# A change to a kernel

A Trainium2 kernel in raw Bass for eight cores. Each change is traced through the code before it is run; then its result is given, and at the end why.

## The inputs

From the reference program:

~~~python
kernel_name = 'mk_macaron_d1_jaxref_4096_d1529a'
def setup_inputs(seed: int = 0):
    np.random.seed(seed)
    _w = jnp.asarray
    def _L0_attn_setup():
        import jax, jax.numpy as jnp
        import numpy as np
        BH = 32
        BW = 32
        key = jax.random.key(seed)
        k1, k2, k3, k4 = jax.random.split(key, 4)
        B, S, K, N = (2, 2048, 4096, 4096)
        data = jax.random.normal(k1, (B, S, K), dtype=jnp.float32)
        weight = jax.random.normal(k2, (N, K), dtype=jnp.float32) * 0.02
        bias = jax.random.normal(k3, (N,), dtype=jnp.float32) * 0.02
        Nb, Kb = (N // BH, K // BW)
        block_on = jax.random.uniform(k4, (Nb, Kb)) < 0.3
        mask = jnp.repeat(jnp.repeat(block_on, BH, axis=0), BW, axis=1).astype(jnp.int32)
        return {'data': data, 'mask': mask, 'weight': weight, 'bias': bias}
    _L0_attn_in = _L0_attn_setup()
    def _L0_ffn_setup():
        import jax, jax.numpy as jnp
        import numpy as np
        O, G, GS = (4096, 32, 128)
        I = G * GS
        B, S = (2, 2048)
        key = jax.random.key(seed)
        k1, k2, k3, k4, k5 = jax.random.split(key, 5)
        x = jax.random.normal(k1, (B, S, I), dtype=jnp.float32)
        qweight = jax.random.randint(k2, (O, G, GS), 0, 16, dtype=jnp.int32)
        scales = jax.random.uniform(k3, (O, G, 1), dtype=jnp.float32) * 0.05 + 0.001
        scaled_zeros = jax.random.normal(k4, (O, G, 1), dtype=jnp.float32) * 0.05
        bias = jax.random.normal(k5, (O,), dtype=jnp.float32) * 0.02
        return {'x': x, 'qweight': qweight, 'scales': scales, 'scaled_zeros': scaled_zeros, 'bias': bias}
    _L0_ffn_in = _L0_ffn_setup()
    _d = {
        "L0_attn_data": _L0_attn_in["data"],
        "L0_attn_mask": _L0_attn_in["mask"],
        "L0_attn_weight": _L0_attn_in["weight"],
        "L0_attn_bias": _L0_attn_in["bias"],
        "L0_ffn_qweight": _L0_ffn_in["qweight"],
        "L0_ffn_scales": _L0_ffn_in["scales"],
        "L0_ffn_scaled_zeros": _L0_ffn_in["scaled_zeros"],
        "L0_ffn_bias": _L0_ffn_in["bias"],
    }
    _x0 = _d["L0_attn_data"]
    _d["L0_attn_data"] = jax.random.normal(jax.random.fold_in(jax.random.key(seed), 1), (4, 2048, 4096), dtype=_x0.dtype)
    del _x0
    return _d
~~~

## The kernel

This version passes the check below.

~~~python
import ml_dtypes
import numpy as np
from contextlib import ExitStack
import concourse.bass as bass
import concourse.mybir as mybir
from concourse.bass_utils import run_bass_kernel_spmd
F32 = mybir.dt.float32
BF16 = mybir.dt.bfloat16
I16 = mybir.dt.int16
I32 = mybir.dt.int32
I8 = mybir.dt.int8
AF = mybir.ActivationFunctionType
ALU = mybir.AluOpType
AX = mybir.AxisListType
D = 4096
TOK = 1024
EPS = 1e-5
NB = 8
NS = 8
NG = 4
NGRP = 3 * NS * NG
NMASK = 64
WTILES = 256
def w_slot(i):
    return i % 3 if i < 16 else (i - 16) % 6
def w_uses(i):
    return len([k for k in range(i + 1) if w_slot(k) == w_slot(i)])
def w_before(i):
    return max([k for k in range(i) if w_slot(k) == w_slot(i)], default=-1)
def by_act(l, k):
    return k < (2 if l else 1)
def copied_by_act(l, t, k):
    return k >= 2 if l else t < 7
def pieces(l, t, k, which):
    return len([1 for n in range(32 * l + 4 * t + k + 1) if which(n // 32, n // 4 % 8, n % 4)])
def tr_bank(l, t, k):
    if l == 0:
        return 4 + k if t < 4 else t + k % (8 - t)
    return k + t if t < 2 else 4 + k
def tr_before(l, t, k):
    b = tr_bank(l, t, k)
    before = [(u, m) for u in range(t + 1) for m in range(4) if (u, m) < (t, k) and tr_bank(l, u, m) == b]
    return before[-1] if before else None
def tr_last(l, b):
    last = [(u, m) for u in range(8) for m in range(4) if tr_bank(l, u, m) == b]
    return last[-1] if last else None
def build_nc():
    nc = bass.Bass("TRN2", target_bir_lowering=False, dynamic_dma_scratch_size=256)
    x_in = nc.dram_tensor("x_in", [TOK, D], F32, kind="ExternalInput").ap()
    qd = nc.dram_tensor("qd", [NS * NG * 4, 128, 1024], I16, kind="ExternalInput").ap()
    wd = nc.dram_tensor("wd", [WTILES, 128, 512], F32, kind="ExternalInput").ap()
    md = nc.dram_tensor("md", [128, 128 * 256], I32, kind="ExternalInput").ap()
    sd = nc.dram_tensor("sd", [32, D], F32, kind="ExternalInput")
    zd = nc.dram_tensor("zd", [32, D], F32, kind="ExternalInput")
    fb = nc.dram_tensor("fb", [1, D], F32, kind="ExternalInput")
    ab = nc.dram_tensor("ab", [1, D], F32, kind="ExternalInput")
    idn = nc.dram_tensor("idn", [128, 128], BF16, kind="ExternalInput").ap()
    y = nc.dram_tensor("y", [TOK, D], F32, kind="ExternalOutput").ap()
    st = ExitStack()
    E = st.enter_context
    R = E(nc.sbuf_tensor("R", [128, NB * D], F32))
    xnT = E(nc.sbuf_tensor("xnT", [128, NB * D], BF16))
    ring = [E(nc.sbuf_tensor(f"ring{i}", [128, 4096], BF16)) for i in range(2)]
    bias_sb = E(nc.sbuf_tensor("bias_sb", [128, 256], F32))
    stats = E(nc.sbuf_tensor("stats", [128, NB * 48], F32))
    idn_sb = E(nc.sbuf_tensor("idn_sb", [128, 128], BF16))
    bm = E(nc.sbuf_tensor("bm", [128, 128], BF16))
    mv = E(nc.sbuf_tensor("mv", [128, 2 * NB], F32))
    istd = E(nc.sbuf_tensor("istd", [128, NB], F32))
    nmi = E(nc.sbuf_tensor("nmi", [128, NB], F32))
    stU = ExitStack()
    S4 = stU.enter_context(nc.sbuf_tensor("S4", [128, 512], F32))
    zf = stU.enter_context(nc.sbuf_tensor("zf", [128, 512], F32))
    Z4 = stU.enter_context(nc.sbuf_tensor("Z4", [128, 512], BF16))
    bmsum = stU.enter_context(nc.sbuf_tensor("bmsum", [128, 128], F32))
    stU.close()
    wst = [E(nc.sbuf_tensor(f"wst{i}", [128, 512], F32)) for i in range(3)]
    stX = ExitStack()
    xnp = [stX.enter_context(nc.sbuf_tensor(f"xnp{i}", [128, 1024], BF16)) for i in range(3)]
    stX.close()
    stM = ExitStack()
    mk = [stM.enter_context(nc.sbuf_tensor(f"mk{i}", [128, 512], I32)) for i in range(3)]
    stM.close()
    wst += [E(nc.sbuf_tensor(f"wst{i}", [128, 512], F32)) for i in range(3, 6)]
    ps = [E(nc.psum_tensor(f"ps{t}", [128, 512], F32)) for t in range(NB)]
    def sem(name):
        return E(nc.semaphore(name))
    s_x = [[sem(f"x_in{t}_{h}") for h in range(2)] for t in range(NB)]
    s_q = [[sem(f"q_in{r}_{c}") for c in range(4)] for r in range(2)]
    s_S = sem("S_in")
    s_zf = sem("zf_in")
    s_b = sem("bias_in")
    s_m = [sem(f"mask_in{i}") for i in range(3)]
    s_wt = [sem(f"wt_in{i}") for i in range(6)]
    s_id = sem("idn_in")
    s_y = sem("y_out")
    p_acc = sem("pe_slab_of_block")
    p_free = sem("pe_chunk_read")
    p_tr = sem("pe_piece_transposed")
    v_prod = sem("v_q_times_scale")
    v_w = sem("v_chunk_dequantized")
    v_wm = sem("v_tile_masked")
    v_ev = sem("v_accumulated")
    v_te = sem("v_piece_copied")
    v_bn = sem("v_bnstats")
    v_agg = sem("v_aggregated")
    v_eps = sem("v_eps")
    v_rcp = sem("v_reciprocal")
    v_neg = sem("v_negmean")
    v_mr = sem("v_mask_summed")
    v_bm = sem("v_blockmask")
    a_istd = sem("a_istd")
    a_nmi = sem("a_nmi")
    a_xn = sem("a_piece")
    a_te = sem("a_piece_copied")
    a_z = sem("a_zeros")
    g_xn = sem("g_piece")
    g_half = sem("g_bias_halved")
    g_b = sem("g_bias")
    def Rap(t, c, n):
        return R[:, t * D + c:t * D + c + n]
    def chunk(G, c):
        return ring[G % 2][:, 1024 * c:1024 * (c + 1)]
    def dq_no(G):
        return G + 1 if G < 32 else 32 if G < 64 else G - 31
    def z_no(l, s):
        return s + 1 if l == 0 else 9 + s
    def block_done(eng, l, s, t):
        if t == 7:
            eng.wait_ge(p_free, 16 * (8 * l + s + 1))
        else:
            eng.wait_ge(p_acc, 7 * (8 * l + s) + t + 1)
    def copied(eng, l, t, k):
        if copied_by_act(l, t, k):
            eng.wait_ge(a_te, pieces(l, t, k, copied_by_act))
        else:
            eng.wait_ge(v_te, pieces(l, t, k, lambda *a: not copied_by_act(*a)))
    def normalized(eng, l, t, k):
        if by_act(l, k):
            eng.wait_ge(a_xn, pieces(l, t, k, lambda a, b, c: by_act(a, c)))
        else:
            eng.wait_ge(g_xn, pieces(l, t, k, lambda a, b, c: not by_act(a, c)))
    def sync_program(sy):
        def load_scales(l, s):
            if l or s:
                sy.wait_ge(v_w, 4 * dq_no(32 * l + 4 * s - 1))
            if l == 2 and s == 0:
                sy.wait_ge(v_wm, WTILES)
            sy.dma_start(out=S4[:], in_=bass.AP(sd, 512 * s, [[D, 32], [0, 4], [1, 512]])).then_inc(s_S, 16)
        def load_zeros(l, s):
            if l or s:
                sy.wait_ge(a_z, z_no(l, s) - 1)
            if l == 2 and s == 0:
                sy.wait_ge(v_wm, WTILES)
            sy.dma_start(out=zf[:], in_=bass.AP(zd, 512 * s, [[D, 32], [0, 4], [1, 512]])).then_inc(s_zf, 16)
        def load_q(G):
            for c in range(4):
                if G >= 2:
                    sy.wait_ge(p_free, 4 * (G - 2) + c + 1)
                sy.dma_start(out=chunk(G, c).bitcast(I16),
                             in_=qd[4 * (G % 32) + c]).then_inc(s_q[G % 2][c], 16)
        def load_wt(G):
            for i in range(8 * (G - 32), 8 * (G - 32) + 8):
                if i < 3:
                    sy.wait_ge(v_w, 4 * 32)
                    sy.wait_ge(v_bm, 1)
                elif 16 <= i < 22 and w_slot(i) >= 3:
                    sy.wait_ge(p_tr, 64)
                else:
                    sy.wait_ge(v_wm, w_before(i) + 1)
                sy.dma_start(out=wst[w_slot(i)][:], in_=wd[i]).then_inc(s_wt[w_slot(i)], 16)
        def load_bias(l, s, h):
            n = 16 * l + 2 * s + h
            if n:
                sy.wait_ge(g_b, 8 * n)
            b = ab if l == 1 else fb
            sy.dma_start(out=bias_sb[:],
                         in_=bass.AP(b, 512 * s + 256 * h, [[0, 128], [1, 256]])).then_inc(s_b, 16)
        def load_x(t):
            for h in range(2):
                sy.dma_start(out=Rap(t, 2048 * h, 2048),
                             in_=x_in[128 * t:128 * (t + 1), 2048 * h:2048 * (h + 1)]).then_inc(s_x[t][h], 16)
        sy.dma_start(out=idn_sb[:], in_=idn).then_inc(s_id, 16)
        load_scales(0, 0)
        load_zeros(0, 0)
        load_q(0)
        load_x(0)
        load_q(1)
        for t in range(1, NB):
            load_x(t)
        load_bias(0, 0, 0)
        load_zeros(0, 1)
        for G in range(2, NGRP):
            l, s, g = G // 32, (G // 4) % 8, G % 4
            if l != 1 and g == 0:
                load_scales(l, s)
                if l == 2 and s == 0:
                    load_zeros(l, s)
            if l == 1:
                load_wt(G)
            else:
                load_q(G)
            if g % 2 == 0:
                load_bias(l, s, g // 2)
            if l != 1 and g == 1 and s < 7:
                load_zeros(l, s + 1)
    def scalar_program(sc):
        def normalize(l, t):
            n = 8 * l + t + 1
            sc.wait_ge(v_rcp, n)
            sc.activation(istd[:, t:t + 1], mv[:, 2 * t + 1:2 * t + 2], AF.Sqrt).then_inc(a_istd, 1)
            sc.wait_ge(a_istd, n)
            sc.wait_ge(v_neg, n)
            sc.activation(nmi[:, t:t + 1], mv[:, 2 * t:2 * t + 1], AF.Identity,
                          scale=istd[:, t:t + 1]).then_inc(a_nmi, 1)
            sc.wait_ge(a_nmi, n)
            if t == 0 and l == 1:
                sc.wait_ge(v_mr, NMASK)
            if t == 0 and l == 2:
                sc.wait_ge(v_wm, WTILES)
            for k in range(4):
                if not by_act(l, k):
                    continue
                i = 32 * l + 4 * t + k
                if i >= 3:
                    sc.wait_ge(p_tr, i - 2)
                sc.activation(xnp[i % 3][:], Rap(t, 1024 * k, 1024), AF.Identity,
                              scale=istd[:, t:t + 1], bias=nmi[:, t:t + 1]).then_inc(a_xn, 1)
        def copy_transposed(l, t):
            for k in range(4):
                if not copied_by_act(l, t, k):
                    continue
                sc.wait_ge(p_tr, 32 * l + 4 * t + k + 1)
                sc.activation(xnT[:, t * D + 1024 * k:t * D + 1024 * (k + 1)],
                              ps[tr_bank(l, t, k)][:].bitcast(BF16), AF.Identity).then_inc(a_te, 1)
        def cast_zeros(l, s):
            sc.wait_ge(s_zf, 16 * z_no(l, s))
            if s:
                sc.wait_ge(v_w, 4 * dq_no(32 * l + 4 * s - 1))
            sc.activation(Z4[:], zf[:], AF.Identity).then_inc(a_z, 1)
        def load_mask(m):
            if m >= 3:
                sc.wait_ge(v_mr, m - 2)
            else:
                sc.wait_ge(p_tr, 32)
            sc.dma_start(out=mk[m % 3][:], in_=md[:, 512 * m:512 * (m + 1)]).then_inc(s_m[m % 3], 16)
        def store(s, t):
            sc.wait_ge(v_ev, 8 * (16 + s) + t + 1)
            sc.dma_start(out=y[128 * t:128 * (t + 1), 512 * s:512 * (s + 1)],
                         in_=Rap(t, 512 * s, 512)).then_inc(s_y, 16)
        for l in range(3):
            if l != 1:
                cast_zeros(l, 0)
            for t in range(NB):
                normalize(l, t)
                if l == 0:
                    copy_transposed(l, t)
                elif t:
                    copy_transposed(l, t - 1)
            if l:
                copy_transposed(l, 7)
            for s in range(NS):
                if l == 0:
                    for m in range(9 * s - 2 if s else 0, min(9 * s + 7, NMASK)):
                        load_mask(m)
                if l != 1 and s < 7:
                    cast_zeros(l, s + 1)
                if l == 2:
                    for t in range(NB):
                        store(s, t)
        sc.wait_ge(s_y, 16 * NS * NB)
    def gpsimd_program(g):
        def normalize(l, t):
            g.wait_ge(a_nmi, 8 * l + t + 1)
            if t == 0 and l == 1:
                g.wait_ge(v_mr, NMASK)
            if t == 0 and l == 2:
                g.wait_ge(v_wm, WTILES)
            for k in range(4):
                if by_act(l, k):
                    continue
                i = 32 * l + 4 * t + k
                if i >= 3:
                    g.wait_ge(p_tr, i - 2)
                g.tensor_scalar(xnp[i % 3][:], Rap(t, 1024 * k, 1024), istd[:, t:t + 1],
                                nmi[:, t:t + 1], ALU.mult, ALU.add).then_inc(g_xn, 1)
        def add_bias(l, s, h):
            g.wait_ge(s_b, 16 * (16 * l + 2 * s + h + 1))
            if l != 1:
                g.tensor_scalar_mul(bias_sb[:], bias_sb[:], 0.5).then_inc(g_half, 1)
                g.wait_ge(g_half, (16 if l == 2 else 0) + 2 * s + h + 1)
            for t in range(NB):
                if s == 0:
                    normalized(g, l, t, 1 if l else 0)
                    normalized(g, l, t, 3)
                r = Rap(t, 512 * s + 256 * h, 256)
                g.tensor_tensor(r, bias_sb[:], r, ALU.add).then_inc(g_b, 1)
        for l in range(3):
            for t in range(NB):
                normalize(l, t)
            for s in range(NS):
                for h in range(2):
                    add_bias(l, s, h)
    def vector_program(v):
        def dequantize(G, c):
            l, s = G // 32, (G // 4) % 8
            n = 4 * (dq_no(G) - 1) + c
            v.wait_ge(s_q[G % 2][c], 16 * ((dq_no(G) - 1) // 2 + 1))
            v.wait_ge(s_S, 16 * z_no(l, s))
            w = chunk(G, c)
            v.tensor_tensor(w.rearrange("p (a b) -> p a b", a=2),
                            w.bitcast(I16).rearrange("p (a b) -> p a b", a=2),
                            bass.AP(S4, 0, [[512, 128], [0, 2], [1, 512]]), ALU.mult).then_inc(v_prod, 1)
            v.wait_ge(v_prod, n + 1)
            v.wait_ge(a_z, z_no(l, s))
            v.tensor_tensor(w.rearrange("p (a b) -> p a b", a=2),
                            w.rearrange("p (a b) -> p a b", a=2),
                            bass.AP(Z4, 0, [[512, 128], [0, 2], [1, 512]]), ALU.add).then_inc(v_w, 1)
        def mask_weights(G, c):
            v.wait_ge(p_free, 4 * (G - 2) + c + 1)
            for h in range(2):
                i = 8 * (G - 32) + 2 * c + h
                v.wait_ge(s_wt[w_slot(i)], 16 * w_uses(i))
                if i == 0:
                    v.wait_ge(v_bm, 1)
                w = ring[G % 2][:, 1024 * c + 512 * h:1024 * c + 512 * (h + 1)]
                v.tensor_tensor(w.rearrange("p (a b) -> p a b", a=4),
                                wst[w_slot(i)][:].rearrange("p (a b) -> p a b", a=4),
                                bass.AP(bm, 0, [[128, 128], [0, 4], [1, 128]]), ALU.mult).then_inc(v_wm, 1)
        def prepare(G, c):
            if 32 <= G < 64:
                mask_weights(G, c)
            else:
                dequantize(G, c)
        def accumulate(l, s, t):
            block_done(v, l, s, t)
            v.wait_ge(g_b, 16 * (8 * l + s) + 8 + t + 1)
            r = Rap(t, 512 * s, 512)
            if l == 1:
                v.tensor_tensor(r, ps[t][:], r, ALU.add).then_inc(v_ev, 1)
            else:
                v.scalar_tensor_tensor(r, ps[t][:], 0.5, r, ALU.mult, ALU.add).then_inc(v_ev, 1)
        def slab_stats(l, s, t):
            if l:
                v.wait_ge(v_ev, 8 * (8 * (l - 1) + s) + t + 1)
                if s == 0:
                    v.wait_ge(v_agg, 8 * (l - 1) + t + 1)
            else:
                v.wait_ge(s_x[t][s // 4], 16)
            v.bn_stats(stats[:, 48 * t + 6 * s:48 * t + 6 * s + 6], Rap(t, 512 * s, 512)).then_inc(v_bn, 1)
        def finish_stats(l, t, bn):
            n = 8 * l + t + 1
            v.wait_ge(v_bn, bn)
            if l:
                v.wait_ge(a_nmi, n - 8)
            v.bn_aggr(mv[:, 2 * t:2 * t + 2], stats[:, 48 * t:48 * t + 48]).then_inc(v_agg, 1)
            v.wait_ge(v_agg, n)
            v.tensor_scalar_add(mv[:, 2 * t + 1:2 * t + 2], mv[:, 2 * t + 1:2 * t + 2], EPS).then_inc(v_eps, 1)
            v.tensor_scalar_mul(mv[:, 2 * t:2 * t + 1], mv[:, 2 * t:2 * t + 1], -1.0).then_inc(v_neg, 1)
            v.wait_ge(v_eps, n)
            v.reciprocal(mv[:, 2 * t + 1:2 * t + 2], mv[:, 2 * t + 1:2 * t + 2]).then_inc(v_rcp, 1)
        def sum_mask(m):
            v.wait_ge(s_m[m % 3], 16 * (m // 3 + 1))
            v.tensor_reduce(bmsum[:, 2 * m:2 * m + 2], mk[m % 3][:].rearrange("p (a b) -> p a b", a=2),
                            AX.X, ALU.add).then_inc(v_mr, 1)
        def mask_share(s, g):
            first = 9 * s - 5 + (4 if g == 2 else 0)
            return max(first, 0), min(max(first + (5 if g == 2 else 4), 0), NMASK)
        def block_mask():
            v.wait_ge(v_mr, NMASK)
            v.tensor_single_scalar(bm[:], bmsum[:], 0.0, ALU.is_gt).then_inc(v_bm, 1)
        def copy_transposed(l, t):
            for k in range(4):
                if copied_by_act(l, t, k):
                    continue
                v.wait_ge(p_tr, 32 * l + 4 * t + k + 1)
                v.tensor_copy(xnT[:, t * D + 1024 * k:t * D + 1024 * (k + 1)],
                              ps[tr_bank(l, t, k)][:].bitcast(BF16)).then_inc(v_te, 1)
        for c in range(4):
            dequantize(0, c)
        for t in range(NB):
            for s in range(NS):
                slab_stats(0, s, t)
            finish_stats(0, t, 8 * (t + 1))
            if t == 0:
                for c in range(4):
                    dequantize(1, c)
        copy_transposed(0, 7)
        for l in range(3):
            for s in range(NS):
                for g in range(3):
                    G = 32 * l + 4 * s + g
                    for c in range(4):
                        if s and l < 2 and (g == 0 or c % 2 == 0):
                            slab_stats(l + 1, s - 1, c if g == 0 else 2 * g + 2 + c // 2)
                        if s or g:
                            prepare(G + 1, c)
                    if l == 0 and g:
                        for m in range(*mask_share(s, g)):
                            sum_mask(m)
                        if s == 7 and g == 2:
                            block_mask()
                G = 32 * l + 4 * s + 3
                if s < 7:
                    for t in range(NB):
                        accumulate(l, s, t)
                        if t < 4:
                            prepare(G + 1, t)
                elif l < 2:
                    for t in range(NB):
                        accumulate(l, s, t)
                        slab_stats(l + 1, s, t)
                        finish_stats(l + 1, t, 64 * (l + 1) + 56 + t + 1)
                        if 1 <= t < 3:
                            prepare(G + 1, 2 * t - 2)
                            prepare(G + 1, 2 * t - 1)
                        if t in (5, 6):
                            copy_transposed(l + 1, t - 5)
                    for t in range(2, NB):
                        copy_transposed(l + 1, t)
                        if 3 <= t < 5:
                            prepare(G + 2, 2 * t - 6)
                            prepare(G + 2, 2 * t - 5)
                else:
                    for t in range(NB):
                        accumulate(l, s, t)
    def tensor_program(te):
        def weights_ready(G, c):
            if 32 <= G < 64:
                te.wait_ge(v_wm, 8 * (G - 32) + 2 * c + 2)
            else:
                te.wait_ge(v_w, 4 * (dq_no(G) - 1) + c + 1)
        def transpose_piece(l, t, k):
            i = 32 * l + 4 * t + k
            normalized(te, l, t, k)
            b = tr_bank(l, t, k)
            if tr_before(l, t, k):
                copied(te, l, *tr_before(l, t, k))
            elif l:
                te.wait_ge(v_ev, 8 * (8 * l - 1) + b + 1)
            for j in range(8):
                ins = te.matmul(ps[b][:].bitcast(BF16)[:, 128 * j:128 * (j + 1)],
                                xnp[i % 3][:, 128 * j:128 * (j + 1)], idn_sb[:],
                                start=True, stop=True, is_transpose=True)
            ins.then_inc(p_tr, 1)
        def block(G, t, tr=None):
            l, s, g = G // 32, (G // 4) % 8, G % 4
            if g == 0 and G:
                te.wait_ge(v_ev, 8 * (8 * l + s - 1) + t + 1)
            if g == 0 and s == 0:
                for k in range(4):
                    copied(te, l, t, k)
                if tr_last(l, t):
                    copied(te, l, *tr_last(l, t))
            for kk in range(8):
                if t == 0 and kk % 2 == 0:
                    weights_ready(G, kk // 2)
                k = 8 * g + kk
                ins = te.matmul(ps[t][:], xnT[:, t * D + 128 * k:t * D + 128 * (k + 1)],
                                ring[G % 2][:, 512 * kk:512 * (kk + 1)],
                                start=(k == 0), stop=(k == 31))
                if t == 7 and kk % 2 == 1:
                    ins.then_inc(p_free, 1)
                elif k == 31:
                    ins.then_inc(p_acc, 1)
                if tr is not None and kk % 2 == 1:
                    transpose_piece(tr[0], tr[1], kk // 2)
        te.wait_ge(s_id, 16)
        for k in range(4):
            transpose_piece(0, 0, k)
        for t in range(NB):
            block(0, t)
            if t < 7:
                for k in range(4):
                    transpose_piece(0, t + 1, k)
            block(1, t)
        for l in range(3):
            G = 32 * l
            if l:
                for t in range(4):
                    block(G, t, (l, t + 2))
                block(G + 1, 0, (l, 6))
                block(G + 1, 1, (l, 7))
                for gg, t0 in ((1, 2), (0, 4), (1, 4)):
                    for t in range(t0, t0 + 2 if t0 == 2 else NB):
                        block(G + gg, t)
            for G in range(32 * l + 2, 32 * l + 32):
                for t in range(NB):
                    block(G, t, (l + 1, t - 6) if G % 32 == 31 and t >= 6 and l < 2 else None)
    with nc.Block() as blk:
        blk.sync(sync_program)
        blk.scalar(scalar_program)
        blk.gpsimd(gpsimd_program)
        blk.vector(vector_program)
        blk.tensor(tensor_program)
    st.close()
    return nc
_CACHE = {}
def _get_nc():
    if "nc" not in _CACHE:
        _CACHE["nc"] = build_nc()
    return _CACHE["nc"]
def kernel(L0_attn_data, L0_attn_mask, L0_attn_weight, L0_attn_bias,
           L0_ffn_qweight, L0_ffn_scales, L0_ffn_scaled_zeros, L0_ffn_bias):
    def by_position(a):
        n = a.shape[0]
        return np.ascontiguousarray(a.reshape(n, 128, 32).transpose(0, 2, 1).reshape(n, D))
    def tiles(w):
        return w.reshape(128, 8, 4, 128, 32).transpose(1, 4, 3, 2, 0).reshape(8, 32, 128, 512)
    x = by_position(np.asarray(L0_attn_data, dtype=np.float32).reshape(8192, D))
    q = tiles(np.asarray(L0_ffn_qweight).reshape(D, D).astype(np.int16))
    qd = np.ascontiguousarray(q.reshape(8, 16, 2, 128, 512).transpose(0, 1, 3, 2, 4).reshape(128, 128, 1024))
    wd = np.ascontiguousarray(tiles(np.asarray(L0_attn_weight, dtype=np.float32)).reshape(256, 128, 512))
    mask = np.asarray(L0_attn_mask).astype(np.int8).reshape(128, 32, 128, 32)
    md = np.ascontiguousarray(mask.transpose(2, 0, 1, 3)).reshape(128, 128 * 1024).view(np.int32)
    sd = by_position(np.asarray(L0_ffn_scales, dtype=np.float32).reshape(D, 32).T)
    zd = by_position(np.asarray(L0_ffn_scaled_zeros, dtype=np.float32).reshape(D, 32).T)
    fb = by_position(np.asarray(L0_ffn_bias, dtype=np.float32).reshape(1, D))
    ab = by_position(np.asarray(L0_attn_bias, dtype=np.float32).reshape(1, D))
    idn = np.eye(128).astype(ml_dtypes.bfloat16)
    common = {"idn": idn, "qd": qd, "wd": wd, "md": md, "sd": sd, "zd": zd, "fb": fb, "ab": ab}
    in_maps = [dict(common, x_in=np.ascontiguousarray(x[TOK * c:TOK * (c + 1)]))
               for c in range(8)]
    nc = _get_nc()
    res = run_bass_kernel_spmd(nc, in_maps, core_ids=list(range(8)))
    out = np.concatenate([np.asarray(res.results[c]["y"]) for c in range(8)], axis=0)
    out = out.reshape(8192, 32, 128).transpose(0, 2, 1).reshape(4, 2048, D)
    return np.ascontiguousarray(out).astype(np.float32)
~~~

## The check

Each version is built for the chip and then run in the instruction-level simulator with its race detector on. The run must end, and the outputs must be finite and agree with the reference within bounds. A version can fail by a data race, a semaphore race, a deadlock, NaN or inf, wrong values, a read of memory that it has not written, or a refusal by the build. The simulator fills memory that was never written with NaN and refuses most reads of bytes that still belong to an earlier tile.

## Change 1, to the kernel above

~~~diff
--- before.py
+++ after.py
@@ -30,19 +30,27 @@
 def by_act(l, k):
     return k < (2 if l else 1)
 def copied_by_act(l, t, k):
-    return k >= 2 if l else t < 7
+    return k == 1 if l else t < 7
+def by_dma(l, t, k):
+    return l > 0 and k >= 2
+def by_pe(l, t, k):
+    return not by_dma(l, t, k)
+def copied_by_dve(l, t, k):
+    return by_pe(l, t, k) and not copied_by_act(l, t, k)
+def dma_uses(n, slot):
+    return len([m for m in range(n + 1) if m % 3 == slot and by_dma(m // 32, m // 4 % 8, m % 4)])
 def pieces(l, t, k, which):
     return len([1 for n in range(32 * l + 4 * t + k + 1) if which(n // 32, n // 4 % 8, n % 4)])
 def tr_bank(l, t, k):
     if l == 0:
         return 4 + k if t < 4 else t + k % (8 - t)
-    return k + t if t < 2 else 4 + k
+    return 2 * t + k if t < 2 else 4 + k if t in (2, 4) else 6 + k
 def tr_before(l, t, k):
     b = tr_bank(l, t, k)
-    before = [(u, m) for u in range(t + 1) for m in range(4) if (u, m) < (t, k) and tr_bank(l, u, m) == b]
+    before = [(u, m) for u in range(t + 1) for m in range(4) if (u, m) < (t, k) and by_pe(l, u, m) and tr_bank(l, u, m) == b]
     return before[-1] if before else None
 def tr_last(l, b):
-    last = [(u, m) for u in range(8) for m in range(4) if tr_bank(l, u, m) == b]
+    last = [(u, m) for u in range(8) for m in range(4) if by_pe(l, u, m) and tr_bank(l, u, m) == b]
     return last[-1] if last else None
 def build_nc():
     nc = bass.Bass("TRN2", target_bir_lowering=False, dynamic_dma_scratch_size=256)
@@ -93,6 +101,7 @@
     s_m = [sem(f"mask_in{i}") for i in range(3)]
     s_wt = [sem(f"wt_in{i}") for i in range(6)]
     s_id = sem("idn_in")
+    s_xt = [sem(f"xn_transposed{i}") for i in range(3)]
     s_y = sem("y_out")
     p_acc = sem("pe_slab_of_block")
     p_free = sem("pe_chunk_read")
@@ -131,10 +140,19 @@
         else:
             eng.wait_ge(p_acc, 7 * (8 * l + s) + t + 1)
     def copied(eng, l, t, k):
-        if copied_by_act(l, t, k):
+        i = 32 * l + 4 * t + k
+        if by_dma(l, t, k):
+            eng.wait_ge(s_xt[i % 3], 16 * dma_uses(i, i % 3))
+        elif copied_by_act(l, t, k):
             eng.wait_ge(a_te, pieces(l, t, k, copied_by_act))
         else:
-            eng.wait_ge(v_te, pieces(l, t, k, lambda *a: not copied_by_act(*a)))
+            eng.wait_ge(v_te, pieces(l, t, k, copied_by_dve))
+    def left_staging(eng, i):
+        l, t, k = i // 32, i // 4 % 8, i % 4
+        if by_dma(l, t, k):
+            eng.wait_ge(s_xt[i % 3], 16 * dma_uses(i, i % 3))
+        else:
+            eng.wait_ge(p_tr, pieces(l, t, k, by_pe))
     def normalized(eng, l, t, k):
         if by_act(l, k):
             eng.wait_ge(a_xn, pieces(l, t, k, lambda a, b, c: by_act(a, c)))
@@ -159,13 +177,13 @@
                     sy.wait_ge(p_free, 4 * (G - 2) + c + 1)
                 sy.dma_start(out=chunk(G, c).bitcast(I16),
                              in_=qd[4 * (G % 32) + c]).then_inc(s_q[G % 2][c], 16)
-        def load_wt(G):
-            for i in range(8 * (G - 32), 8 * (G - 32) + 8):
+        def load_wt(first, last):
+            for i in range(first, last):
                 if i < 3:
                     sy.wait_ge(v_w, 4 * 32)
                     sy.wait_ge(v_bm, 1)
                 elif 16 <= i < 22 and w_slot(i) >= 3:
-                    sy.wait_ge(p_tr, 64)
+                    left_staging(sy, 61 + (w_slot(i) - 3 - 61) % 3)
                 else:
                     sy.wait_ge(v_wm, w_before(i) + 1)
                 sy.dma_start(out=wst[w_slot(i)][:], in_=wd[i]).then_inc(s_wt[w_slot(i)], 16)
@@ -176,6 +194,12 @@
             b = ab if l == 1 else fb
             sy.dma_start(out=bias_sb[:],
                          in_=bass.AP(b, 512 * s + 256 * h, [[0, 128], [1, 256]])).then_inc(s_b, 16)
+        def transpose_pieces(l, t):
+            for k in range(2, 4):
+                i = 32 * l + 4 * t + k
+                normalized(sy, l, t, k)
+                dst = bass.AP(xnT, t * D + 1024 * k, [[NB * D, 128], [128, 8], [1, 128]])
+                sy.dma_start(out=dst, in_=xnp[i % 3][:], transpose=True).then_inc(s_xt[i % 3], 16)
         def load_x(t):
             for h in range(2):
                 sy.dma_start(out=Rap(t, 2048 * h, 2048),
@@ -196,10 +220,23 @@
                 load_scales(l, s)
                 if l == 2 and s == 0:
                     load_zeros(l, s)
-            if l == 1:
-                load_wt(G)
+            if G % 32 == 1:
+                transpose_pieces(l, 0)
+                transpose_pieces(l, 1)
+            if G == 33:
+                load_wt(8, 11)
+                for t in range(2, 7):
+                    transpose_pieces(l, t)
+                load_wt(11, 13)
+                transpose_pieces(l, 7)
+                load_wt(13, 16)
+            elif l == 1:
+                load_wt(8 * (G - 32), 8 * (G - 32) + 8)
             else:
                 load_q(G)
+            if G == 65:
+                for t in range(2, NB):
+                    transpose_pieces(l, t)
             if g % 2 == 0:
                 load_bias(l, s, g // 2)
             if l != 1 and g == 1 and s < 7:
@@ -223,14 +260,14 @@
                     continue
                 i = 32 * l + 4 * t + k
                 if i >= 3:
-                    sc.wait_ge(p_tr, i - 2)
+                    left_staging(sc, i - 3)
                 sc.activation(xnp[i % 3][:], Rap(t, 1024 * k, 1024), AF.Identity,
                               scale=istd[:, t:t + 1], bias=nmi[:, t:t + 1]).then_inc(a_xn, 1)
         def copy_transposed(l, t):
             for k in range(4):
                 if not copied_by_act(l, t, k):
                     continue
-                sc.wait_ge(p_tr, 32 * l + 4 * t + k + 1)
+                sc.wait_ge(p_tr, pieces(l, t, k, by_pe))
                 sc.activation(xnT[:, t * D + 1024 * k:t * D + 1024 * (k + 1)],
                               ps[tr_bank(l, t, k)][:].bitcast(BF16), AF.Identity).then_inc(a_te, 1)
         def cast_zeros(l, s):
@@ -281,7 +318,7 @@
                     continue
                 i = 32 * l + 4 * t + k
                 if i >= 3:
-                    g.wait_ge(p_tr, i - 2)
+                    left_staging(g, i - 3)
                 g.tensor_scalar(xnp[i % 3][:], Rap(t, 1024 * k, 1024), istd[:, t:t + 1],
                                 nmi[:, t:t + 1], ALU.mult, ALU.add).then_inc(g_xn, 1)
         def add_bias(l, s, h):
@@ -371,9 +408,9 @@
             v.tensor_single_scalar(bm[:], bmsum[:], 0.0, ALU.is_gt).then_inc(v_bm, 1)
         def copy_transposed(l, t):
             for k in range(4):
-                if copied_by_act(l, t, k):
+                if not copied_by_dve(l, t, k):
                     continue
-                v.wait_ge(p_tr, 32 * l + 4 * t + k + 1)
+                v.wait_ge(p_tr, pieces(l, t, k, by_pe))
                 v.tensor_copy(xnT[:, t * D + 1024 * k:t * D + 1024 * (k + 1)],
                               ps[tr_bank(l, t, k)][:].bitcast(BF16)).then_inc(v_te, 1)
         for c in range(4):
@@ -414,13 +451,13 @@
                         if 1 <= t < 3:
                             prepare(G + 1, 2 * t - 2)
                             prepare(G + 1, 2 * t - 1)
+                        if t >= 4:
+                            copy_transposed(l + 1, t - 4)
+                    for t in range(4, NB):
+                        copy_transposed(l + 1, t)
                         if t in (5, 6):
-                            copy_transposed(l + 1, t - 5)
-                    for t in range(2, NB):
-                        copy_transposed(l + 1, t)
-                        if 3 <= t < 5:
-                            prepare(G + 2, 2 * t - 6)
-                            prepare(G + 2, 2 * t - 5)
+                            prepare(G + 2, 2 * t - 10)
+                            prepare(G + 2, 2 * t - 9)
                 else:
                     for t in range(NB):
                         accumulate(l, s, t)
@@ -463,8 +500,8 @@
                     ins.then_inc(p_free, 1)
                 elif k == 31:
                     ins.then_inc(p_acc, 1)
-                if tr is not None and kk % 2 == 1:
-                    transpose_piece(tr[0], tr[1], kk // 2)
+                if tr is not None and kk % 4 == 3:
+                    transpose_piece(tr[0], tr[1], kk // 4)
         te.wait_ge(s_id, 16)
         for k in range(4):
             transpose_piece(0, 0, k)
@@ -477,13 +514,10 @@
         for l in range(3):
             G = 32 * l
             if l:
-                for t in range(4):
-                    block(G, t, (l, t + 2))
-                block(G + 1, 0, (l, 6))
-                block(G + 1, 1, (l, 7))
-                for gg, t0 in ((1, 2), (0, 4), (1, 4)):
-                    for t in range(t0, t0 + 2 if t0 == 2 else NB):
-                        block(G + gg, t)
+                for t in range(NB):
+                    block(G, t, (l, t + 2) if t < 6 else None)
+                for t in range(NB):
+                    block(G + 1, t)
             for G in range(32 * l + 2, 32 * l + 32):
                 for t in range(NB):
                     block(G, t, (l + 1, t - 6) if G % 32 == 31 and t >= 6 and l < 2 else None)
~~~

### Trace

1. Hunks, in order.
 - Helpers: `copied_by_act` is k == 1 when l > 0. New `by_dma` (l > 0, k >= 2), `by_pe`, `copied_by_dve` and `dma_uses`. `tr_bank` is remapped, and `tr_before`/`tr_last` count PE pieces only.
 - New semaphores `s_xt[0..2]`; `copied` gains a DMA arm; new `left_staging`.
 - Sync: `load_wt(first, last)`, the staging wait for tiles 19..21, `transpose_pieces` from `xnp` into `xnT`, and its places at G = 33 and 65.
 - Scalar and gpsimd: `left_staging(i - 3)`; `p_tr` counts become PE-only.
 - Vector: the copies move to t >= 4 and `prepare(G + 2)` to t = 5, 6.
 - Tensor: two transposes per block; block order becomes all of G, then all of G+1.

2. Counts. Layer 0 is all PE, so `p_tr` reaches 32. Layers 1 and 2 add two per t: piece 32 gives 33, 33 gives 34, 36 gives 35, 61 gives 48. PE visits t ascending with `kk // 4` = 0, 1, which is the order `pieces` assumes. `load_mask` still waits `p_tr, 32`. No leftover `i - 2` wait on `p_tr` is seen.

3. Banks for l > 0: t=0 uses 0,1; t=1 uses 2,3; t=2 and 4 use 4,5; t=3,5,6,7 use 6,7. Can a transpose land in the bank a block is accumulating in? block(31,6) fills bank 6 with transposes in 0,1; block(31,7) fills 7, transposes 2,3; block(32,0) and (32,2) use 4,5; (32,1), (32,3), (32,4), (32,5) use 6,7. None coincide. First uses wait `v_ev, 8 * (8 * l - 1) + b + 1`. Reuses, such as (1,6,0) after (1,5,0), wait `copied`. block(32,t) waits `tr_last`: bank 4's is (4,0), bank 6's (7,0), bank 7's (7,1). Vector and Scalar reads of a bank are thus ordered against PE writes, as the Trainium skill requires per bank and quadrant.

4. Staging reuse. Slot 2 carries 32 (act), 35 (gpsimd), 38 (gpsimd), 41 (act). Piece 35 waits `p_tr` 33; 38 waits `s_xt[2]` 16; 41 waits `dma_uses(38, 2)` = 2, so 32. In slot 1, DMA 34 is followed by PE pieces 37 and 40, then DMA 43; 37 waited for 34's full 16, so 34 had landed before 43 is issued. One semaphore therefore never has two DMAs in flight, and no partial counts mix.

5. Alias with `wst[3..5]`: each `xnp[i]` has the 2048 bytes of `wst[i+3]`. Tile 19 (slot 3): 61 + (-61 % 3 = 2) = 63, mod 3 = 0, DMA. Slot 4: 61, PE, `p_tr` 48. Slot 5: 62, DMA. Each names the final piece in its slot. Layer 2 staging still waits `v_wm, WTILES`.

6. May DMA overwrite `xnT` while block(31,t) still reads it? Piece 3 covers k 24..31, exactly what G=31 reads. Sync waits `g_xn`; gpsimd waited `a_nmi`; that follows `v_rcp`, `slab_stats`' wait on `v_ev`, and `block_done` of block(31,t). For t=7 this is `p_free` 128. The chain orders the overwrite. PE's later reads in block(32,t) wait `copied` for all four k, hence the full `s_xt` count.

7. Deadlock, the layer 0 to 1 turn. Sync at G=32 loads tiles 0..7; tile 7 needs `v_wm` 5, met at vector t=2. `load_bias(1,0,0)` needs `g_b` 128, all of layer 0's. Then 34, 35, 38, 39 are transposed. Act 37 needs DMA 34; gpsimd 35 needs PE piece 32 from block(31,6); both proceed. Vector t=4 copies (1,0), t=5 copies (1,1), t=6 waits piece 40.
 Piece 40 is in block(32,0) at kk=3. That block needs pieces (1,0,*), `v_wm` up to 8, and bank 4 at `v_ev` 61; all precede vector t=6. Piece 45 into bank 7 needs `v_ev` 64, which vector t=7 gives before copy (1,3). No cycle.

8. Middle and end of that turn. Sync: tiles 8..10 (`v_wm` 6, 7, 8), transposes t=2..6, tiles 11, 12, transposes t=7, tiles 13..15. Vector at second-loop t=5 copies (1,5), then masks tiles 8..11, stalling at 11 until sync finishes t=6. Piece 59 needs PE piece 56 in block(32,4), whose bank 6 needs (1,5,0) copied, already done. Tile 11 wants `v_wm` 9 and tile 12 wants 10: both come from tiles 8, 9.
 Vector t=6 copies (1,6), masks 12, and stalls at 13. Sync's t=7 needs piece 63, hence PE piece 60 in block(32,5), hence (1,6,0) copied: done before the stall. Tiles 13, 14 and 15 want `v_wm` 11, 12 and 13. The splits 8-11, 11-13 and 13-16 fit.

9. Layer 1 to 2. At G=64 sync needs `v_wm` 256 and `p_free` up to 252; both come before block(63,7) ends. At G=65 transposes t=0,1 precede `load_q(65)`, which needs `p_free` 253..256 from block(63,7); PE piece 69 follows the last increment. Act 69 needs DMA 66, issued before `load_q(65)`. Transposes t=2..7 then follow, and vector's `prepare(65)` at t=5 finds its data loaded. `load_zeros(2,1)` waits only for the cast at layer 2's start. It runs on.

10. Legality and layout. `transpose=True` is issued only from SP, so there is one crossbar stream; the Trainium skill warns of silent corruption only when two streams transpose together, and asks nothing of ordinary DMAs beside it. Operands are bf16, 128 partitions, destination SBUF, with offsets in multiples of 2048 bytes. Partition comes from dim 0 of the destination, stepping `NB * D`, one row of `xnT`.
 PE gives xnT[p, 128j+q] = xnp[q, 128j+p]. The DMA's [128, 8, 128] destination means the same if the 1024 source columns split as (j p). How the builder maps a 2-D source onto a 3-D destination is not printed; it stays the open risk.

11. `copied_by_act` at k == 1 gives `a_te` one per t; `copied_by_dve` gives `v_te` k == 0. Scalar's order normalize(t), copy(t-1) matches: (1,5,1) is copied after normalize(1,6), whose act 57 needs DMA 54, already on sync's list. Three more semaphores stay under the 256 on the core, of which some are reserved.

12. Weighing: waits, banks, staging and order close. The riskiest new access is the DMA write into `xnT`, closed by `normalized(sy, l, t, k)` before it and the `s_xt` arm of `copied` after it. The remaining doubt is the transposing DMA's block layout or a builder refusal of its shape. Forecast: it should pass.

Verdict before the run: it passes the check (chance of passing: 76 in 100).

### Result

The version passed the check. It also gave the right result on a Trainium2 chip.

## Why change 1 passed

A near version deadlocked:

~~~text
DeadlockException: Deadlock detected!
simulate(): machine quiescent with 5 timeline(s) still parked — deadlock:
  Core 0: PE waits for DVE, DVE waits for SP, SP waits for PL, PL waits for PE.
  Core 0: PE is stuck at I-8932 (EventSemaphore, just before kernel.py:496): v_tile_masked (Sem146) is 11 and must be >= 12. DVE I-4175 (TensorTensor, kernel.py:364) would add 1, but comes 1 instruction after I-4174, where DVE is stuck; 244 more instructions would add to it.
[cut]
~~~

From that version to this one:

~~~diff
--- before.py
+++ after.py
@@ -45,5 +45,5 @@
     if l == 0:
         return 4 + k if t < 4 else t + k % (8 - t)
-    return 2 * t + k if t < 2 else 4 + 2 * (t % 2) + k
+    return 2 * t + k if t < 2 else 4 + k if t in (2, 4) else 6 + k
 def tr_before(l, t, k):
     b = tr_bank(l, t, k)
@@ -455,8 +455,8 @@
                             copy_transposed(l + 1, t - 4)
                     for t in range(4, NB):
-                        if t < 6:
-                            prepare(G + 2, 2 * t - 8)
-                            prepare(G + 2, 2 * t - 7)
                         copy_transposed(l + 1, t)
+                        if t in (5, 6):
+                            prepare(G + 2, 2 * t - 10)
+                            prepare(G + 2, 2 * t - 9)
                 else:
                     for t in range(NB):
@@ -515,11 +515,8 @@
             G = 32 * l
             if l:
-                for t in range(4):
-                    block(G, t, (l, t + 2))
-                block(G + 1, 0, (l, 6))
-                block(G + 1, 1, (l, 7))
-                for gg, t0 in ((1, 2), (0, 4), (1, 4)):
-                    for t in range(t0, t0 + 2 if t0 == 2 else NB):
-                        block(G + gg, t)
+                for t in range(NB):
+                    block(G, t, (l, t + 2) if t < 6 else None)
+                for t in range(NB):
+                    block(G + 1, t)
             for G in range(32 * l + 2, 32 * l + 32):
                 for t in range(NB):
~~~

The easiest place to break is the layer 0 to 1 turn. SP loads tile 11 only after `for t in range(2, 7):` of `transpose_pieces`. That loop needs Pool piece 59, which waits for PE piece 56.

In the near version piece 56 sat in `block(G + 1, 0, (l, 6))`, after its kk = 2 wait. There `weights_ready(33, 1)` asks for 8 + 2 + 2 = 12, and tile 11 supplies the twelfth. The message shows this ring: `v_tile_masked` is 11 and must reach 12, DVE waits for SP, SP for PL, PL for PE. Pieces 59 and 56 are inferred from the code, since the message names only engines there.

Now `block(G, t, (l, t + 2) if t < 6 else None)` puts piece 56 in block(32,4), whose weights need at most 8. Two other lines are needed with it. `tr_bank` sends t = 6 to banks 6 and 7, because block(32,4) accumulates in bank 4. `if t in (5, 6):` masks tiles 8..11 only after copying (1,4) and (1,5); block(32,4) needs the first, and piece 56's bank 6 needs the second. The rule is the code's own: engines wait in queue order, so no ring may form.

The trace in hindsight. The forecast was right. Step 8 decided it: it takes piece 59 to piece 56 in block(32,4), finds (1,5,0) copied before DVE stalls at tile 11, and checks the 8-11, 11-13, 13-16 splits. Those counts recompute: tiles 11 and 12 want `v_wm` 9 and 10, and 13, 14, 15 want 11, 12, 13. Step 3's bank map and step 7's `v_ev` 61 and 64 also recompute.



Step 10 left the transposing DMA's block layout open, resting on unseen builder behaviour. The passing check and the right result on the chip settle that doubt. Step 12 names the write into `xnT` as riskiest; the near version shows that the tile order of step 8 was the narrower place.

To carry over. When staged DMAs and weight loads share one issuing queue, follow each stalled load through staging reuse to the PE piece that frees it. Check that PE reaches that piece without needing the stalled load's data, and that DVE's copies for it precede DVE's own stall.
